# A change to a kernel

A Trainium2 kernel in Tile for eight cores. Each change is traced through the code before it is run; then its result is given, and at the end why.

## The inputs

From the reference program:

~~~python
kernel_name = 'mk_flamingo_gated_d2_seqx_r8_1dc51c'
~~~

The reference program's inputs, by name, type and shape, before any split over the cores:

~~~text
x: bfloat16 [4, 256, 128]
ctx_1024: bfloat16 [4, 256, 128]
g_xattn: bfloat16 [2]
g_ffn: bfloat16 [2]
L0_xattn_Wq: bfloat16 [128, 128]
L0_xattn_Wk: bfloat16 [128, 128]
L0_xattn_Wv: bfloat16 [128, 128]
L0_xattn_gru_wih: bfloat16 [384, 128]
L0_xattn_gru_whh: bfloat16 [384, 128]
L0_xattn_gru_bih: bfloat16 [384]
L0_xattn_gru_bhh: bfloat16 [384]
L0_xattn_slot_norm_w: bfloat16 [128]
L0_xattn_input_norm_w: bfloat16 [128]
L0_ffn_gate_w: bfloat16 [8, 128]
L0_ffn_We: bfloat16 [8, 128, 128]
L1_xattn_Wq: bfloat16 [128, 64]
L1_xattn_bq: bfloat16 [64]
L1_xattn_Wk: bfloat16 [128, 64]
L1_xattn_bk: bfloat16 [64]
L1_xattn_Wv: bfloat16 [128, 64]
L1_xattn_bv: bfloat16 [64]
L1_xattn_Wo: bfloat16 [1024, 128]
L1_xattn_bo: bfloat16 [128]
L1_ffn_W1: bfloat16 [8, 128, 512]
L1_ffn_b1: bfloat16 [8, 512]
L1_ffn_W2: bfloat16 [8, 512, 128]
L1_ffn_b2: bfloat16 [8, 128]
L1_ffn_Wr: bfloat16 [128, 8]
L1_ffn_br: bfloat16 [8]
~~~

## The kernel

This version passes the check below.

~~~python
import concourse.bass as bass
from concourse import mybir
from concourse.masks import make_identity
F32 = mybir.dt.float32
BF = mybir.dt.bfloat16
ALU = mybir.AluOpType
AF = mybir.ActivationFunctionType
AX = mybir.AxisListType
def input_shard_spec():
    return {
        "x": (("core_a", "core_b"), None, None),
        "ctx_1024": (("core_a", "core_b"), None, None),
    }
def bf16_of(v):
    import ml_dtypes
    return float(ml_dtypes.bfloat16(v))
def kernel(tc, ins, outs):
    nc = tc.nc
    V, S, G, PE, SY = nc.vector, nc.scalar, nc.gpsimd, nc.tensor, nc.sync
    out = outs[0]
    with tc.sbuf_pool(name="sb", bufs=1) as sb, tc.psum_pool(name="ps", bufs=1) as ps:
        cnt = [0]
        def T(shape, dt=F32, name=None):
            cnt[0] += 1
            return sb.tile(shape, dt, name=name or f"t{cnt[0]}")
        def P(tag, shape=(128, 512), dt=F32):
            cnt[0] += 1
            return ps.tile(list(shape), dt, tag=tag, name=f"p{cnt[0]}")
        def row(name):
            return ins[name].rearrange("(o d) -> o d", o=1)
        def col(name):
            return ins[name].rearrange("(d o) -> d o", o=1)
        with tc.manual_schedule():
            xs = T([128, 2, 128], BF, "xs")
            cs = T([128, 2, 128], BF, "cs")
            wk = T([128, 128], BF, "wk")
            wq = T([128, 128], BF, "wq")
            wv = T([128, 128], BF, "wv")
            wih = T([128, 3, 128], BF, "wih")
            whh = T([128, 3, 128], BF, "whh")
            swb = T([128, 2], BF, "swb")
            bn = T([128, 128], BF, "bn")
            gt = T([128, 4], BF, "gt")
            gw = T([8, 128], BF, "gw")
            we = T([128, 8, 128], BF, "we")
            wq1 = T([128, 64], BF, "wq1")
            wk1 = T([128, 64], BF, "wk1")
            wv1 = T([128, 64], BF, "wv1")
            bqkv = T([64, 3], BF, "bqkv")
            wo = T([128, 8, 128], BF, "wo")
            bo0 = T([128, 128], BF, "bo0")
            wr = T([128, 8], BF, "wr")
            br0 = T([128, 8], BF, "br0")
            b14 = T([128, 8, 128], BF, "b14")
            b2 = T([128, 128], BF, "b2")
            w3b = T([128, 128], BF, "w3b")
            w1 = T([128, 8, 512], BF, "w1")
            w2 = T([128, 8, 4, 128], BF, "w2")
            zt = T([128, 256], BF, "zt")
            def warm(n, bank):
                p = P(bank, (128, 256))
                for _ in range(n):
                    PE.matmul(p[:], lhsT=zt[:, 0:128], rhs=zt[:], start=True, stop=True)
            stx = T([128, 9], F32, "stx")
            dum = T([128, 1], F32, "dum")
            dum2 = T([128, 1], F32, "dum2")
            ident = T([128, 128], BF, "ident")
            identf = T([128, 128], F32, "identf")
            mh = T([128, 4], F32, "mh")
            eps2 = T([128, 128], BF, "eps2")
            half0 = T([128, 128], BF, "half0")
            one0 = T([128, 128], BF, "one0")
            ones2 = T([128, 2], BF, "ones2")
            ghb = T([128, 384], BF, "ghb")
            blk = T([128, 4, 128], BF, "blk")
            ehi = bf16_of(1e-6)
            SY.dma_start(out=xs[:], in_=ins["x"][0].rearrange("(p t) d -> p t d", t=2))
            S.dma_start(out=cs[:], in_=ins["ctx_1024"][0].rearrange("(p t) d -> p t d", t=2))
            V.memset(zt[:], 0.0)
            V.memset(ident[:], 1.0)
            warm(1, "s0")
            halft = PE.snap((PE.partition_id() % 2) * 128)
            warm(6, "s0")
            halfv = V.snap(V.partition_id() % 2)
            G.affine_select(out=ident[:], in_=ident[:], compare_op=ALU.is_equal, fill=0.0, base=0, pattern=[[-1, 128]], channel_multiplier=1)
            G.memset(dum[:], 0.0)
            G.memset(mh[:], -0.5)
            G.dma_start(out=swb[:, 0:1], in_=col("L0_xattn_slot_norm_w"))
            SY.dma_start(out=wk[:], in_=ins["L0_xattn_Wk"][:, :])
            S.dma_start(out=wq[:], in_=ins["L0_xattn_Wq"][:, :])
            SY.dma_start(out=swb[:, 1:2], in_=col("L0_xattn_input_norm_w"))
            S.dma_start(out=wv[:], in_=ins["L0_xattn_Wv"][:, :])
            SY.dma_start(out=wih[:], in_=ins["L0_xattn_gru_wih"].rearrange("(t p) d -> p t d", p=128))
            G.dma_start(out=whh[:], in_=ins["L0_xattn_gru_whh"].rearrange("(t p) d -> p t d", p=128))
            S.activation(dum2[:], dum[:], AF.Exp)
            V.memset(ghb[:], 0.0)
            SY.dma_start(out=ghb[0:1, 0:256], in_=row("L0_xattn_gru_bih")[:, 0:256])
            SY.dma_start(out=ghb[32:33, :], in_=row("L0_xattn_gru_bhh"))
            SY.dma_start(out=bn[:], in_=row("L0_xattn_gru_bih")[:, 256:384].broadcast_to([128, 128]))
            SY.dma_start(out=gt[:, 0:2], in_=row("g_xattn").broadcast_to([128, 2]))
            SY.dma_start(out=gt[:, 2:4], in_=row("g_ffn").broadcast_to([128, 2]))
            SY.dma_start(out=we[:], in_=ins["L0_ffn_We"].rearrange("e d m -> d e m"))
            SY.dma_start(out=gw[:], in_=ins["L0_ffn_gate_w"][:, :])
            for i, (w, b) in enumerate((("q", wq1), ("k", wk1), ("v", wv1))):
                SY.dma_start(out=b[:], in_=ins["L1_xattn_W" + w][:, :])
                SY.dma_start(out=bqkv[:, i : i + 1], in_=col("L1_xattn_b" + w))
            SY.dma_start(out=wo[:], in_=ins["L1_xattn_Wo"].rearrange("(j p) d -> p j d", p=128))
            SY.dma_start(out=wr[:], in_=ins["L1_ffn_Wr"][:, :])
            def rpow(o, i):
                n = i.shape[1]
                G.tensor_tensor(o, i, mh[:, 0:n], op=ALU.pow)
            st = T([128, 2, 6], F32, "st")
            mv = T([128, 2, 2], F32, "mv")
            junk = T([128, 256], F32, "junk")
            pv = T([128, 6], F32, "pv")
            pr = T([128, 6], F32, "pr")
            xc = T([128, 2, 128], BF, "xc")
            xcT = T([128, 256], BF, "xcT")
            ctxT = T([128, 256], BF, "ctxT")
            swf = T([128, 2], F32, "swf")
            cen = T([128, 128], BF, "cen")
            m1 = T([128, 128], BF, "m1")
            g = T([128, 256], BF, "g")
            ctxw = T([128, 256], BF, "ctxw")
            wvT = T([128, 128], BF, "wvT")
            vcT = T([128, 256], BF, "vcT")
            wihT = T([128, 384], BF, "wihT")
            vp = T([128, 2, 384], BF, "vp")
            whhT = T([128, 384], BF, "whhT")
            dr = T([128, 2, 128], BF, "dr")
            th = T([128, 4], F32, "th")
            thh = T([128, 2], F32, "thh")
            zc = T([128, 128], BF, "zc")
            Hs = [T([128, 2, 132], F32, f"H{i}") for i in range(3)]
            H = Hs[0][:, :, 0:128]
            sqj = T([128, 132], F32, "sqj")
            HT = T([128, 256], BF, "HT0")
            hh = T([128, 2, 128], F32, "hh")
            for t in range(2):
                V.bn_stats(st[:, t, :], xs[:, t, :])
            pc = P("t0", (128, 2, 128), BF)
            for t in range(2):
                PE.transpose(pc[:, t, :], cs[:, t, :], ident[:])
            for t in range(2):
                V.bn_aggr(mv[:, t, :], st[:, t, :])
            def ttr_c(t):
                V.tensor_tensor_reduce(out=junk[:, t * 128 : t * 128 + 128], in0=cs[:, t, :], in1=cs[:, t, :], scale=1 / 128, scalar=1e-6, op0=ALU.mult, op1=ALU.add, accum_out=pv[:, 4 + t : 5 + t])
            V.tensor_scalar(xc[:, 0, :], xs[:, 0, :], mv[:, 0, 0:1], None, op0=ALU.subtract)
            V.tensor_scalar(pv[:, 0:2], mv[:, :, 1], 1.0 + 1e-6, 1e-11, op0=ALU.mult, op1=ALU.add)
            V.tensor_scalar(pv[:, 2:4], mv[:, :, 1], 0.25, 0.25e-5, op0=ALU.mult, op1=ALU.add)
            G.memset(ones2[:], 1.0)
            rpow(pr[:, 0:4], pv[:, 0:4])
            V.tensor_scalar(xc[:, 1, :], xs[:, 1, :], mv[:, 1, 0:1], None, op0=ALU.subtract)
            ttr_c(0)
            V.tensor_copy(swf[:, 1:2], swb[:, 1:2])
            V.tensor_scalar(ctxw[:], pc[:].rearrange("p a b -> p (a b)"), swf[:, 1:2], None, op0=ALU.mult)
            ttr_c(1)
            V.tensor_scalar(swf[:, 0:1], swb[:, 0:1], 128.0 ** -0.5, None, op0=ALU.mult)
            rpow(pr[:, 4:6], pv[:, 4:6])
            warm(2, "s0")
            pm = P("a0", (128, 128))
            PE.matmul(pm[:], lhsT=wk[:], rhs=wq[:], start=True, stop=True)
            S.copy(m1[:], pm[:])
            S.copy(identf[:], ident[:])
            px = P("t1", (128, 2, 128), BF)
            for t in range(2):
                PE.transpose(px[:, t, :], xc[:, t, :], ident[:])
            S.copy(ctxT[:], pc[:].rearrange("p a b -> p (a b)"))
            V.tensor_copy(xcT[:], px[:].rearrange("p a b -> p (a b)"))
            warm(2, "s0")
            pg = []
            for mt in range(2):
                p = P(("a1", "s1")[mt], (128, 128))
                PE.matmul(p[:], lhsT=m1[:], rhs=ctxw[:, mt * 128 : mt * 128 + 128], start=True, stop=True)
                pg.append(p)
            pwv = P("g0", (128, 128), BF)
            PE.transpose(pwv[:], wv[:], ident[:])
            def row_bcast(rs, tag):
                rp = P(tag, (128, 256))
                for t in range(2):
                    PE.transpose(rp[:, t * 128 : t * 128 + 128], rs[:, t : t + 1].to_broadcast([128, 128]), identf[:])
                return rp
            rp = row_bcast(pr, "g1")
            S.activation(g[:, 0:128], pg[0][:], AF.Copy, scale=swf[:, 0:1])
            S.copy(wvT[:], pwv[:])
            rbc = T([128, 256], F32, "rbc0")
            S.copy(rbc[:], rp[:])
            V.tensor_scalar(g[:, 128:256], pg[1][:], swf[:, 0:1], None, op0=ALU.mult)
            def scores(HT, halves):
                sp = [P(("g" if halves else "s") + str(i), (128, 256)) for i in range(2)]
                if halves:
                    for k in range(2):
                        for mt in range(2):
                            PE.matmul(sp[mt][:, k * 128 : k * 128 + 128], lhsT=g[:, mt * 128 : mt * 128 + 128], rhs=HT[:, k * 128 : k * 128 + 128], start=True, stop=True)
                else:
                    for mt in range(2):
                        PE.matmul(sp[mt][:], lhsT=g[:, mt * 128 : mt * 128 + 128], rhs=HT[:], start=True, stop=True)
                return sp
            for t in range(2):
                V.tensor_scalar(dr[:, t, :], ident[:], pr[:, 2 + t : 3 + t], None, op0=ALU.mult)
            sp = scores(xcT, False)
            pvc = P("a1", (128, 256))
            PE.matmul(pvc[:], lhsT=wvT[:], rhs=ctxw[:], start=True, stop=True)
            ph = P("t1", (128, 2, 128))
            for t in range(2):
                PE.matmul(ph[:, t, :], lhsT=xc[:, t, :], rhs=dr[:, t, :], start=True, stop=True)
            pw = P("a0", (128, 2, 128), BF)
            for t in range(2):
                PE.transpose(pw[:, t, :], wih[:, t, :], ident[:])
            pwn = P("g1", (128, 128), BF)
            PE.transpose(pwn[:], wih[:, 2, :], ident[:])
            S.copy(vcT[:], pvc[:])
            S.copy(HT[:], ph[:].rearrange("p a b -> p (a b)"))
            S.copy(wihT[:, 256:384], pwn[:])
            S.activation(wihT[:, 0:256], pw[:].rearrange("p a b -> p (a b)"), AF.Copy, scale=0.5)
            pwh = P("g0", (128, 3, 128), BF)
            for t in range(3):
                PE.transpose(pwh[:, t, :], whh[:, t, :], ident[:])
            for t in range(2):
                G.tensor_scalar(H[:, t, :], xc[:, t, :], pr[:, 2 + t : 3 + t], 0.0, op0=ALU.mult, op1=ALU.add)
            G.tensor_scalar(hh[:], H, 0.5, 0.0, op0=ALU.mult, op1=ALU.add)
            G.tensor_scalar(cen[:], ident[:], 1.0, -1.0 / 128, op0=ALU.mult, op1=ALU.add)
            G.memset(half0[:], 0.0)
            G.memset(eps2[:], 0.0)
            G.memset(half0[0:1, :], 0.5)
            G.memset(half0[32:33, :], 0.5)
            G.memset(eps2[0:1, :], ehi)
            G.memset(eps2[32:33, :], 1e-6 - ehi)
            G.memset(one0[:], 0.0)
            G.memset(one0[0:1, :], 1.0)
            G.memset(bo0[:], 0.0)
            G.memset(br0[:], 0.0)
            G.memset(b14[:], 0.0)
            for i in (1, 2):
                G.memset(Hs[i][:, 0, 128:129], (128 * 4e-6) ** 0.5)
            G.memset(b2[:], 0.0)
            G.memset(stx[:, 6:8], 0.0)
            G.memset(stx[:, 8:9], 128e-5)
            G.memset(w3b[:], 0.0)
            SY.dma_start(out=bo0[0:1, :], in_=row("L1_xattn_bo"))
            SY.dma_start(out=br0[0:1, :], in_=row("L1_ffn_br"))
            SY.dma_start(out=b14[0:4, :, :], in_=ins["L1_ffn_b1"].rearrange("e (c h) -> c e h", c=4))
            SY.dma_start(out=b2[0:8, :], in_=ins["L1_ffn_b2"][:, :])
            SY.dma_start(out=w1[:], in_=ins["L1_ffn_W1"].rearrange("e d h -> d e h"))
            SY.dma_start(out=w2[:], in_=ins["L1_ffn_W2"].rearrange("e (c p) d -> p e c d", p=128))
            W = {}
            gs = T([8, 1], F32, "gs")
            ident2 = T([128, 64], BF, "ident2")
            W["ident2"] = ident2
            def late_small():
                G.tensor_tensor(ident2[:], ident[:, 0:64], ident[:, 64:128], op=ALU.add)
            def late_pool():
                bf32 = T([64, 3])
                G.tensor_copy(bf32[:], bqkv[:])
                G.tensor_scalar(thh[:, 0:1], th[:, 0:1], 0.25, 0.0, op0=ALU.mult, op1=ALU.add)
                G.tensor_scalar(thh[:, 1:2], th[:, 0:1], -0.5, 0.0, op0=ALU.mult, op1=ALU.add)
                bqb = T([64, 128], BF, "bqb")
                G.tensor_scalar(bqb[:], bqkv[:, 0:1].to_broadcast([64, 128]), 0.125, 0.0, op0=ALU.mult, op1=ALU.add)
                W["bf32"], W["bqb"] = bf32, bqb
                late_small()
            def late_small2():
                gwc = T([8, 128])
                V.scalar_tensor_tensor(gwc[:], gs[:, 0:1].to_broadcast([8, 128]), -1.0 / 128, gw[:], op0=ALU.mult, op1=ALU.add)
                W["gwc"] = gwc
            wec = T([128, 8, 128], BF, "wec")
            wecf = wec[:].rearrange("p e m -> p (e m)")
            W["wecf"] = wecf
            def late_g0():
                wef = we[:].rearrange("p e m -> p (e m)")
                W["pe"] = [P(f"a{i}") for i in range(2)]
                for i in range(2):
                    if i == 1:
                        yield
                    PE.matmul(W["pe"][i][:], lhsT=cen[:], rhs=wef[:, i * 512 : i * 512 + 512], start=True, stop=True)
            def late_e0(pvp):
                V.tensor_copy(wecf[:, 0:512], W["pe"][0][:])
                V.tensor_scalar(vp[:, 0, :], pvp[0][:], pr[:, 4:5], None, op0=ALU.mult)
                S.activation(vp[:, 1, :], pvp[1][:], AF.Copy, scale=pr[:, 5:6])
            def late_g1():
                pk = P("a0")
                for i, w in enumerate((wk1, wv1)):
                    PE.matmul(pk[0:64, i * 256 : i * 256 + 256], lhsT=w[:], rhs=ctxT[:], start=True, stop=True)
                yield
                po = P("a1")
                PE.matmul(po[:, 0:8], lhsT=W["gwc"][:], rhs=identf[0:8, 0:8], start=True, stop=True)
                PE.matmul(po[0:64, 256:384], lhsT=wq1[:], rhs=ident[:], start=True, stop=True)
                for j in range(8):
                    PE.matmul(po[0:64, 128:256], lhsT=W["ident2"][:], rhs=wo[:, j, :], start=j == 0, stop=j == 7)
                W["pk"], W["po"] = pk, po
            kT = T([64, 256], BF, "kT")
            vT = T([64, 256], BF, "vT")
            gwT = T([128, 8], F32, "gwT")
            wos = T([64, 128], BF, "wos")
            wqT = T([64, 128], BF, "wqT")
            ak = T([128, 256], BF, "ak")
            bqk = T([128, 256], F32, "bqk")
            v1 = T([128, 2, 128], BF, "v1")
            def late_kv(i, dst):
                S.activation(dst[:], W["pk"][0:64, i * 256 : i * 256 + 256], AF.Identity, bias=W["bf32"][:, i + 1 : i + 2])
            def late_e1():
                po = W["po"]
                late_kv(0, kT)
                qs = T([64, 1])
                V.tensor_reduce(qs[:], po[0:64, 256:384], axis=AX.X, op=ALU.add)
                V.tensor_copy(gwT[:], po[:, 0:8])
                V.tensor_scalar(qs[:], qs[:], 1.0 / 128, None, op0=ALU.mult)
                V.tensor_copy(wos[:], po[0:64, 128:256])
                V.tensor_scalar(wqT[:], po[0:64, 256:384], qs[:, 0:1], 0.125, op0=ALU.subtract, op1=ALU.mult)
            def late_g2():
                pa = P("a0", (128, 2, 256))
                PE.matmul(pa[:, 0, :], lhsT=wqT[:], rhs=kT[:], start=True, stop=True)
                PE.matmul(pa[:, 1, :], lhsT=W["bqb"][:], rhs=kT[:], start=True, stop=True)
                yield
                pb = P("a1", (128, 2, 128))
                for t in range(2):
                    PE.matmul(pb[:, t, :], lhsT=one0[:], rhs=bo0[:], start=True, stop=False)
                    PE.matmul(pb[:, t, :], lhsT=vT[:, t * 128 : t * 128 + 128], rhs=wos[:], start=False, stop=True)
                W["pa"], W["pb"] = pa, pb
            def late_e2():
                S.copy(ak[:], W["pa"][:, 0, :])
                S.copy(bqk[:], W["pa"][:, 1, :])
                S.copy(v1[:], W["pb"][:])
            x1 = T([128, 128], F32, "x1")
            xown = T([128, 128], F32, "xown")
            hx = T([128, 128], F32, "hx")
            rs = None
            for it in range(3):
                last = it == 2
                tiles = [0] if last else [0, 1]
                nt = len(tiles)
                if it > 0:
                    ss = T([128, 2], F32, f"ss{it}")
                    rs = T([128, 2], F32, f"rs{it}")
                    S.activation(sqj[:, 0:129], Hs[it][:, 0, 0:129], AF.Square, scale=128.0 ** -0.5, accum_out=ss[:, 0:1])
                    V.tensor_tensor_reduce(out=junk[:, 0:128], in0=H[:, 1, :], in1=H[:, 1, :], scale=1 / 128, scalar=4e-6, op0=ALU.mult, op1=ALU.add, accum_out=ss[:, 1:2])
                    G.memset(sqj[:, 0:1], 0.0)
                    rpow(rs[:], ss[:])
                    if not last:
                        G.tensor_scalar(hh[:], H, 0.5, 0.0, op0=ALU.mult, op1=ALU.add)
                        late_pool()
                    HT = T([128, 256], BF, f"HT{it}")
                    for t in range(2):
                        p = P(f"t{t}", (128, 128))
                        PE.transpose(p[:], H[:, t, :], identf[:])
                        S.copy(HT[:, t * 128 : t * 128 + 128], p[:])
                    scp = scores(HT, True)
                    sp = [T([128, 256], F32, f"sp{it}{i}") for i in range(2)]
                    for i in range(2):
                        S.copy(sp[i][:], scp[i][:])
                    if it == 1:
                        late_e0(pvp)
                    else:
                        Hown = T([128, 128], F32, "Hown")
                        V.tensor_copy(Hown[:], H[:, bass.ds(halfv, 1), :].rearrange("p a b -> p (a b)"))
                        V.tensor_copy(xown[:], xs[:, bass.ds(halfv, 1), :].rearrange("p a b -> p (a b)"))
                        V.tensor_scalar(hx[:], Hown[:], thh[:, 0:1], None, op0=ALU.mult)
                        late_e1()
                    V.tensor_copy(junk[:, 0:1], sp[0][:, 0:1])
                    warm((3, 2, 0)[it], "t1")
                    rbc = row_bcast(rs, "t0")
                def own(ap, t):
                    return ap[:, bass.ds(halft, 128)] if last else ap[:, t * 128 : t * 128 + 128]
                ssb = T([128, 2, 256], F32, f"ssb{it}")
                E = T([128, 2, 256], BF, f"E{it}")
                sm = T([128, 2], F32, f"sm{it}")
                rb = T([128, 2], BF, f"rb{it}")
                mx = T([128, 2], F32, f"mx{it}")
                nmx = T([128, 2], F32, f"nmx{it}")
                v2 = T([128, 2, 384], BF, f"v2{it}")
                for mt in range(2):
                    V.tensor_tensor_reduce(out=ssb[:, mt, :], in0=sp[mt][:], in1=rbc[:], scale=pr[:, 4 + mt : 5 + mt], scalar=-3.0e38, op0=ALU.mult, op1=ALU.max, accum_out=mx[:, mt : mt + 1])
                    if mt == 0 and it > 0:
                        S.mul(nmx[:, 0:1], mx[:, 0:1], -1.0)
                    else:
                        V.tensor_scalar(nmx[:, mt : mt + 1], mx[:, mt : mt + 1], -1.0, None, op0=ALU.mult)
                    S.activation(E[:, mt, :], ssb[:, mt, :], AF.Exp, bias=nmx[:, mt : mt + 1], accum_out=sm[:, mt : mt + 1])
                if it == 1:
                    V.tensor_reduce(gs[:], gw[:], axis=AX.X, op=ALU.add)
                if it == 0:
                    S.activation(th[:], gt[:], AF.Tanh)
                    V.tensor_scalar(whhT[:], pwh[:].rearrange("p a b -> p (a b)"), 0.25, None, op0=ALU.mult)
                    pvp = []
                    for t in range(2):
                        p = P(f"s{t}", (128, 384))
                        PE.matmul(p[:], lhsT=vcT[:, t * 128 : t * 128 + 128], rhs=wihT[:], start=True, stop=True)
                        pvp.append(p)
                ghp = []
                for t in tiles:
                    p = P("a1" if last else f"a{t}", (128, 384))
                    PE.matmul(p[:], lhsT=half0[:], rhs=ghb[:], start=True, stop=False)
                    ghp.append(p)
                for t in tiles:
                    PE.matmul(ghp[t][:], lhsT=own(HT, t), rhs=whhT[:], start=False, stop=True)
                if it == 0:
                    gxp = [[(P(f"g{t}", (128, 256)), 0, 256)] for t in tiles]
                else:
                    gxp = [[(P(f"{b}{t}", (128, 128)), k * 128, k * 128 + 128) for k, b in enumerate("gs")] for t in tiles]
                def gate_in(t, k):
                    if it == 0:
                        return gxp[t][0][0][:, k * 128 : k * 128 + 128]
                    return gxp[t][k][0][:]
                den = P("t0", (128, 2))
                PE.matmul(den[:], lhsT=eps2[:], rhs=ones2[:], start=True, stop=False)
                if it > 0:
                    warm(5, "t1")
                ghz = T([128, 2, 256], BF, f"ghz{it}")
                ghn = T([128, 2, 128], BF, f"ghn{it}")
                def gh_evict():
                    for t in tiles:
                        S.copy(ghz[:, t, :], ghp[t][:, 0:256])
                    for t in tiles:
                        S.copy(ghn[:, t, :], ghp[t][:, 256:384])
                    if last:
                        late_kv(1, vT)
                rd = T([128, 2], F32, f"rd{it}")
                dd = T([128, 2, 128], BF, f"dd{it}")
                def dens(mt):
                    for t in tiles:
                        PE.matmul(den[:, t : t + 1], lhsT=own(E[:, mt, :], t), rhs=rb[:, mt : mt + 1], start=False, stop=mt == 1 and t == tiles[-1])
                gxn = {}
                def gxn_mm(t):
                    gxn[t] = P(("t1", "t0")[t], (128, 128))
                    PE.matmul(gxn[t][:], lhsT=dd[:, t, :], rhs=bn[:], start=True, stop=False)
                    PE.matmul(gxn[t][:], lhsT=dd[:, t, :], rhs=ghn[:, t, :], start=False, stop=False)
                    for mt in range(2):
                        PE.matmul(gxn[t][:], lhsT=own(E[:, mt, :], t), rhs=v2[:, mt, 256:384], start=False, stop=False)
                rbf = T([128, 2], F32, f"rbf{it}")
                for mt in range(2):
                    if it == 0:
                        V.reciprocal(rbf[:, mt : mt + 1], sm[:, mt : mt + 1])
                    with nc.allow_low_precision(reason="bf16 matmul operand"):
                        V.reciprocal(rb[:, mt : mt + 1], sm[:, mt : mt + 1])
                    if it == 0 and mt == 0:
                        rcb = T([128, 1], F32, "rcb")
                        V.tensor_tensor(rcb[:], pr[:, 4:5], rbf[:, 0:1], op=ALU.mult)
                        S.activation(v2[:, 0, 0:256], pvp[0][:, 0:256], AF.Copy, scale=rcb[:, 0:1])
                        V.tensor_copy(junk[:, 0:1], pvp[1][:, 0:1])
                    elif it == 0:
                        V.tensor_scalar(v2[:, mt, 0:256], pvp[mt][:, 0:256], pr[:, 4 + mt : 5 + mt], rbf[:, mt : mt + 1], op0=ALU.mult, op1=ALU.mult)
                    else:
                        V.tensor_scalar(v2[:, mt, :], vp[:, mt, :], rb[:, mt : mt + 1], None, op0=ALU.mult)
                gh_evict()
                dens(0)
                dens(1)
                for t in tiles:
                    V.tensor_scalar(dd[:, t, :], ident[:], den[:, t : t + 1], None, op0=ALU.mult)
                    if t == 0:
                        V.reciprocal(rd[:, 0:nt], den[:, 0:nt])
                    for o, a, b in gxp[t]:
                        PE.matmul(o[:], lhsT=own(E[:, 0, :], t), rhs=v2[:, 0, a:b], start=True, stop=False)
                for t in tiles:
                    for o, a, b in gxp[t]:
                        PE.matmul(o[:], lhsT=own(E[:, 1, :], t), rhs=v2[:, 1, a:b], start=False, stop=False)
                    for o, a, b in gxp[t]:
                        PE.matmul(o[:], lhsT=dd[:, t, :], rhs=ghz[:, t, a:b], start=False, stop=True)
                if it == 0:
                    for mt in range(2):
                        V.tensor_scalar(v2[:, mt, 256:384], pvp[mt][:, 256:384], pr[:, 4 + mt : 5 + mt], rbf[:, mt : mt + 1], op0=ALU.mult, op1=ALU.mult)
                for t in tiles:
                    gxn_mm(t)
                if it == 1:
                    late_small2()
                late = (late_g0, late_g1, late_g2)[it]()
                if last:
                    next(late)
                tz = T([128, 2, 256], F32, f"tz{it}")
                tr = T([128, 2, 128], BF, f"tr{it}")
                zH = T([128, 2, 128], F32, f"zH{it}")
                zz = T([128, 2, 128], F32, f"zz{it}")
                nn = T([128, 2, 128], BF, f"nn{it}")
                zn = T([128, 2, 128], BF, f"zn{it}")
                tt = T([128, 2, 128], BF, f"tt{it}")
                mm = T([128, 2, 128], BF, f"mm{it}")
                for k in range(2):
                    for t in tiles:
                        sl = slice(k * 128, k * 128 + 128)
                        S.activation((tr[:, t, :], tz[:, t, sl])[k], gate_in(t, k), AF.Tanh, scale=rd[:, t : t + 1])
                for t in tiles:
                    V.tensor_tensor(tt[:, t, :], tr[:, t, :], ghn[:, t, :], op=ALU.mult)
                for t in tiles:
                    PE.matmul(gxn[t][:], lhsT=dd[:, t, :], rhs=tt[:, t, :], start=False, stop=True)
                    S.activation(nn[:, t, :], gxn[t][:], AF.Tanh, scale=rd[:, t : t + 1])
                for _ in late:
                    pass
                if it == 0:
                    S.copy(wecf[:, 512:1024], W["pe"][1][:])
                if last:
                    late_e2()
                    V.scalar_tensor_tensor(zz[:, 0, :], tz[:, 0, 128:256], 1.0, hx[:], op0=ALU.add, op1=ALU.mult)
                    V.tensor_scalar(zc[:], tz[:, 0, 128:256], 1.0, thh[:, 1:2], op0=ALU.subtract, op1=ALU.mult)
                    V.tensor_tensor(zH[:, 0, :], zz[:, 0, :], xown[:], op=ALU.add)
                    V.tensor_tensor(mm[:, 0, :], zc[:], nn[:, 0, :], op=ALU.mult)
                    px1 = P("s1", (128, 128))
                    PE.matmul(px1[:], lhsT=zH[:, 0, :], rhs=identf[:], start=True, stop=False)
                    PE.matmul(px1[:], lhsT=mm[:, 0, :], rhs=ident[:], start=False, stop=True)
                    V.tensor_tensor(x1[:], mm[:, 0, :], zH[:, 0, :], op=ALU.add)
                else:
                    G.tensor_scalar(zn[:, 1, :], tz[:, 1, 128:256], 1.0, -1.0, op0=ALU.mult, op1=ALU.add)
                    V.tensor_scalar(zn[:, 0, :], tz[:, 0, 128:256], 1.0, None, op0=ALU.subtract)
                    for t in tiles:
                        V.scalar_tensor_tensor(zH[:, t, :], tz[:, t, 128:256], 1.0, hh[:, t, :], op0=ALU.add, op1=ALU.mult)
                    Hn = Hs[it + 1][:, :, 0:128]
                    for t in tiles:
                        V.tensor_tensor(mm[:, t, :], zn[:, t, :], nn[:, t, :], op=ALU.mult)
                        if t == 0:
                            V.tensor_copy(junk[:, 0:1], zn[:, 1, 0:1])
                    for t in tiles:
                        V.tensor_tensor(Hn[:, t, :], zH[:, t, :], mm[:, t, :], op=ALU.subtract)
                    H = Hn
                    if it == 0:
                        G.memset(blk[:], 1.0)
                    if it == 1:
                        G.affine_select(out=blk[:], in_=blk[:], compare_op=ALU.is_equal, fill=0.0, base=0, pattern=[[-1, 4], [0, 128]], channel_multiplier=1)
            ec = T([128, 1], F32, "ec")
            G.memset(ec[:], 2.718281828459045)
            blkf = blk[:].rearrange("p c t -> p (c t)")
            def stats(x, name):
                mv = T([128, 2], F32, name + "m")
                r = T([128, 1], F32, name + "r")
                V.bn_stats(stx[:, 0:6], x[:])
                V.bn_aggr(mv[:], stx[:])
                rpow(r[:], mv[:, 1:2])
                return mv[:, 0:1], r
            p = px1
            warm(3, "s0")
            _, r1 = stats(x1, "l1")
            f1 = T([128, 1], F32, "f1")
            G.tensor_tensor(f1[:], r1[:], th[:, 2:3], op=ALU.mult)
            x1Tf = T([128, 128], F32, "x1Tf")
            S.copy(x1Tf[:], p[:])
            x1Tb = T([128, 128], BF, "x1Tb")
            S.copy(x1Tb[:], p[:])
            lgp = P("t1", (128, 8))
            PE.matmul(lgp[:], lhsT=x1Tf[:], rhs=gwT[:], start=True, stop=True)
            yp = []
            cuts = ((0, 256, "g0"), (256, 640, "g1"), (640, 1024, "s0"))
            for a, b, tag in cuts:
                p = P(tag)
                PE.matmul(p[:, 0 : b - a], lhsT=x1Tb[:], rhs=wecf[:, a:b], start=True, stop=True)
                yp.append(p)
            ys = T([128, 8, 128], BF, "ys")
            ysf = ys[:].rearrange("p e m -> p (e m)")
            m8 = T([128, 8], F32, "m8")
            d0 = T([128, 8], F32, "d0")
            e0 = T([128, 8], F32, "e0")
            me = T([128, 8], F32, "me")
            sw0 = T([128, 1], F32, "sw0")
            V.max(m8[:], lgp[:])
            V.tensor_scalar(d0[:], lgp[:], m8[:, 0:1], None, op0=ALU.subtract)
            S.copy(ysf[:, 0:256], yp[0][:, 0:256])
            S.copy(dum2[:], r1[:])
            S.activation(e0[:], d0[:], AF.Exp, scale=r1[:, 0:1])
            V.tensor_copy(ysf[:, 256:640], yp[1][:, 0:384])
            V.scalar_tensor_tensor(me[:], lgp[:], m8[:, 1:2], e0[:], op0=ALU.is_ge, op1=ALU.mult, accum_out=sw0[:])
            S.copy(ysf[:, 640:1024], yp[2][:, 0:384])
            warm(6, "a0")
            dg = T([128, 8, 128], BF, "dg")
            p = P("t0", (128, 128))
            rw0 = T([128, 1], F32, "rw0")
            for e in (0, 4, 1, 2, 5, 3, 6, 7):
                if e == 3:
                    V.reciprocal(rw0[:], sw0[:])
                if e < 4:
                    V.tensor_scalar(dg[:, e, :], ident[:], me[:, e : e + 1], None, op0=ALU.mult)
                elif e < 6:
                    G.tensor_scalar(dg[:, e, :], ident[:], me[:, e : e + 1], 0.0, op0=ALU.mult, op1=ALU.add)
                else:
                    S.activation(dg[:, e, :], ident[:], AF.Copy, scale=me[:, e : e + 1])
            for i, e in enumerate((0, 6, 1, 4, 2, 7, 5, 3)):
                PE.matmul(p[:], lhsT=dg[:, e, :], rhs=ys[:, e, :], start=i == 0, stop=i == 7)
            fac0 = T([128, 1], F32, "fac0")
            V.tensor_tensor(fac0[:], rw0[:], f1[:], op=ALU.mult)
            x2 = T([128, 128], F32, "x2")
            V.scalar_tensor_tensor(x2[:], p[:], fac0[:, 0:1], x1[:], op0=ALU.mult, op1=ALU.add)
            warm(2, "a0")
            p = P("t0", (128, 128))
            PE.transpose(p[:], x2[:], identf[:])
            warm(2, "a0")
            _, r2v = stats(x2, "l2")
            x2T = T([128, 128], BF, "x2T")
            S.copy(x2T[:], p[:])
            p = P("s0", (128, 256))
            PE.matmul(p[:], lhsT=x2T[:], rhs=ak[:], start=True, stop=True)
            pw1 = P("a1")
            PE.matmul(pw1[:], lhsT=cen[:], rhs=w1[:, 0, :], start=True, stop=True)
            w1c = T([128, 512], BF, "w1c")
            pb1 = P("g1", (128, 1))
            PE.matmul(pb1[:], lhsT=b14[:, 7, :], rhs=ident[:, 3:4], start=True, stop=True)
            S.copy(w1c[:], pw1[:])
            b17 = T([128, 1], F32, "b17")
            S.copy(b17[:], pb1[:])
            warm(8, "a0")
            s2 = T([128, 256], F32, "s2")
            V.scalar_tensor_tensor(s2[:], p[:], r2v[:, 0:1], bqk[:], op0=ALU.mult, op1=ALU.add)
            nm2 = T([128, 1], F32, "nm2")
            V.tensor_reduce(nm2[:], s2[:], axis=AX.X, op=ALU.max, negate=True)
            pb = T([128, 2, 128], BF, "pb")
            sm2 = T([128, 1], F32, "sm2")
            S.activation(pb[:].rearrange("p a b -> p (a b)"), s2[:], AF.Exp, bias=nm2[:, 0:1], accum_out=sm2[:])
            dum3 = T([128, 1], F32, "dum3")
            S.activation(dum3[:], sm2[:], AF.Gelu)
            pT = T([128, 256], BF, "pT")
            ap_ = P("s1", (128, 128))
            pps = [P(f"t{i}", (128, 128), BF) for i in range(2)]
            for t in range(2):
                PE.transpose(pps[t][:], pb[:, t, :], ident[:])
            hps = {}
            def hbias(e, tag):
                hps[e] = P(tag)
                n = 384 if e == 7 else 512
                PE.matmul(hps[e][:, 0:n], lhsT=b14[:, e, :], rhs=blkf[:, 0:n], start=True, stop=False)
            hbias(0, "a0")
            ra = T([128, 1], F32, "ra")
            V.reciprocal(ra[:], sm2[:])
            for t in range(2):
                V.tensor_copy(pT[:, t * 128 : t * 128 + 128], pps[t][:])
                PE.matmul(ap_[:], lhsT=pT[:, t * 128 : t * 128 + 128], rhs=v1[:, t, :], start=t == 0, stop=t == 1)
            V.tensor_tensor(ra[:], ra[:], th[:, 1:2], op=ALU.mult)
            x3 = T([128, 128], F32, "x3")
            V.scalar_tensor_tensor(x3[:], ap_[:], ra[:, 0:1], x2[:], op0=ALU.mult, op1=ALU.add)
            hbias(1, "a1")
            hbias(2, "g0")
            p3 = P("t0", (128, 128))
            PE.transpose(p3[:], x3[:], identf[:])
            x3T = T([128, 128], BF, "x3T")
            S.copy(x3T[:], p3[:])
            hbias(3, "g1")
            hbias(4, "s0")
            pg0 = [P(f"t{k}", (128, 256)) for k in range(2)]
            for k in range(2):
                PE.matmul(pg0[k][:], lhsT=x3T[:], rhs=w1c[:, k * 256 : k * 256 + 256], start=True, stop=True)
            g0 = [T([128, 2, 128], BF, f"g0h{k}") for k in range(2)]
            S.copy(g0[0][:].rearrange("p a b -> p (a b)"), pg0[0][:])
            hbias(5, "s1")
            m3v, r3 = stats(x3, "l3")
            xc3 = T([128, 128], BF, "xc3")
            V.tensor_scalar(xc3[:], x3[:], m3v, None, op0=ALU.subtract)
            dr3 = T([128, 128], BF, "dr3")
            V.tensor_scalar(dr3[:], ident[:], r3[:, 0:1], None, op0=ALU.mult)
            V.tensor_copy(g0[1][:].rearrange("p a b -> p (a b)"), pg0[1][:])
            p = P("t0", (128, 128))
            PE.matmul(p[:], lhsT=xc3[:], rhs=dr3[:], start=True, stop=True)
            for c in range(4):
                PE.matmul(hps[0][:, c * 128 : c * 128 + 128], lhsT=g0[c // 2][:, c % 2, :], rhs=dr3[:], start=False, stop=c == 3)
            hbias(6, "t1")
            xnT = T([128, 128], BF, "xnT")
            S.copy(xnT[:], p[:])
            lg2 = P("t0", (128, 8))
            def up(e):
                for c in range(4):
                    PE.matmul(hps[e][:, c * 128 : c * 128 + 128], lhsT=w1[:, e, c * 128 : c * 128 + 128], rhs=xnT[:], start=e == 7 and c == 3, stop=c == 3 or (e == 7 and c == 2))
            hTs = {}
            def gelu(e, *cuts):
                if e not in hTs:
                    hTs[e] = T([128, 512], BF, f"hT{e}")
                for a, b in cuts or ((0, 512),):
                    S.activation(hTs[e][:, a:b], hps[e][:, a:b], AF.Gelu, **({"bias": b17[:, 0:1]} if (e, a) == (7, 384) else {}))
            n8 = T([128, 8], F32, "n8")
            d2 = T([128, 1], F32, "d2")
            ed = T([128, 1], F32, "ed")
            k1 = T([128, 8], F32, "k1")
            k2 = T([128, 8], F32, "k2")
            mg = T([128, 8], F32, "mg")
            sw = T([128, 1], F32, "sw")
            rw = T([128, 1], F32, "rw")
            w3 = T([128, 8], F32, "w3")
            w3T = T([128, 128], BF, "w3T")
            gelu(0)
            PE.matmul(lg2[:], lhsT=one0[:], rhs=br0[:], start=True, stop=False)
            PE.matmul(lg2[:], lhsT=xnT[:], rhs=wr[:], start=False, stop=True)
            V.max(n8[:], lg2[:])
            V.tensor_tensor(d2[:], n8[:, 1:2], n8[:, 0:1], op=ALU.subtract)
            G.tensor_tensor(ed[:], ec[:], d2[:], op=ALU.pow)
            V.tensor_scalar(k1[:], lg2[:], n8[:, 0:1], None, op0=ALU.is_ge)
            V.scalar_tensor_tensor(k2[:], lg2[:], n8[:, 1:2], k1[:], op0=ALU.is_ge, op1=ALU.subtract)
            V.scalar_tensor_tensor(mg[:], k2[:], ed[:, 0:1], k1[:], op0=ALU.mult, op1=ALU.add, accum_out=sw[:])
            V.reciprocal(rw[:], sw[:])
            G.tensor_copy(w3b[:, 0:8], mg[:])
            V.tensor_scalar(w3[:], mg[:], rw[:, 0:1], th[:, 3:4], op0=ALU.mult, op1=ALU.mult)
            V.tensor_tensor(rw[:], rw[:], th[:, 3:4], op=ALU.mult)
            ytiles = {}
            def y(e, tag):
                ytiles[e] = P(tag, (128, 128))
                for c in range(4):
                    PE.matmul(ytiles[e][:], lhsT=hTs[e][:, c * 128 : c * 128 + 128], rhs=w2[:, e, c, :], start=c == 0, stop=c == 3)
            acc = {0: x3, 1: None}
            def accum(e):
                a = T([128, 128], F32 if e < 6 else BF, f"x4_{e}")
                k = e % 2
                if acc[k] is None:
                    V.tensor_scalar(a[:], ytiles[e][:], w3[:, e : e + 1], None, op0=ALU.mult)
                else:
                    V.scalar_tensor_tensor(a[:], ytiles[e][:], w3[:, e : e + 1], acc[k][:], op0=ALU.mult, op1=ALU.add)
                acc[k] = a
            up(1)
            gelu(1)
            up(2)
            gelu(2)
            y(0, "a0")
            accum(0)
            up(3)
            gelu(3)
            hbias(7, "t0")
            up(4)
            gelu(4)
            y(1, "a1")
            accum(1)
            up(5)
            pw3 = P("g0", (128, 128), BF)
            PE.transpose(pw3[:], w3b[:], ident[:])
            S.copy(w3T[:], pw3[:])
            gelu(5)
            up(6)
            gelu(6)
            y(2, "g1")
            pb2 = P("g0", (128, 128))
            PE.matmul(pb2[:], lhsT=w3T[:], rhs=b2[:], start=True, stop=True)
            a = T([128, 128], F32, "x4_b")
            V.scalar_tensor_tensor(a[:], pb2[:], rw[:, 0:1], acc[1][:], op0=ALU.mult, op1=ALU.add)
            acc[1] = a
            accum(2)
            up(7)
            gelu(7, (0, 384), (384, 512))
            for e, tag in ((3, "a0"), (4, "s0"), (5, "s1"), (6, "t1"), (7, "a1")):
                y(e, tag)
                accum(e)
            x4 = T([128, 128], BF, "x4")
            V.tensor_tensor(x4[:], acc[0][:], acc[1][:], op=ALU.add)
        every = [sb.tile([32, 8, 128], BF, name=f"every{i}") for i in range(4)]
        with tc.collective(replica_groups=[list(range(8))], shared_outs=[e[:] for e in every], sems=4) as cc:
            for i in range(4):
                cc.remote_dma_broadcast_einops(every[i][:], x4[i * 32 : i * 32 + 32, :], remote_sem=cc.sems[i], repeat="R p f -> S p R f")
            for i in range(4):
                cc.wait_inc(cc.sems[i], 16, acquire=[every[i][:]])
        for i in range(4):
            (SY, G, S, SY)[i].dma_start(out=out[:, i * 64 : i * 64 + 64, :].rearrange("b (p h) f -> p b h f", h=2), in_=every[i][:].rearrange("p (b h) f -> p b h f", h=2))
~~~

## The check

Each version is built for the chip and then run in the instruction-level simulator with its race detector on. The run must end, and the outputs must be finite and agree with the reference within bounds. A version can fail by a data race, a semaphore race, a deadlock, NaN or inf, wrong values, a read of memory that it has not written, or a refusal by the build. The simulator fills memory that was never written with NaN and refuses most reads of bytes that still belong to an earlier tile. Tile gives a tile its slot at its first write; tiles of one tag take their slots in the order in which the code first writes them, while other ready work may be reordered; a deadlock over slots is found when the kernel is built.

## Change 1, to the kernel above

~~~diff
--- before.py
+++ after.py
@@ -275,7 +275,6 @@
             def late_e0(pvp):
                 V.tensor_copy(wecf[:, 0:512], W["pe"][0][:])
                 V.tensor_scalar(vp[:, 0, :], pvp[0][:], pr[:, 4:5], None, op0=ALU.mult)
-                S.activation(vp[:, 1, :], pvp[1][:], AF.Copy, scale=pr[:, 5:6])
             def late_g1():
                 pk = P("a0")
                 for i, w in enumerate((wk1, wv1)):
@@ -299,7 +298,6 @@
                 S.activation(dst[:], W["pk"][0:64, i * 256 : i * 256 + 256], AF.Identity, bias=W["bf32"][:, i + 1 : i + 2])
             def late_e1():
                 po = W["po"]
-                late_kv(0, kT)
                 qs = T([64, 1])
                 V.tensor_reduce(qs[:], po[0:64, 256:384], axis=AX.X, op=ALU.add)
                 V.tensor_copy(gwT[:], po[:, 0:8])
@@ -346,7 +344,7 @@
                     scp = scores(HT, True)
                     sp = [T([128, 256], F32, f"sp{it}{i}") for i in range(2)]
                     for i in range(2):
-                        S.copy(sp[i][:], scp[i][:])
+                        S.activation(sp[i][:], scp[i][:], AF.Copy, scale=pr[:, 4 + i : 5 + i])
                     if it == 1:
                         late_e0(pvp)
                     else:
@@ -368,13 +366,14 @@
                 nmx = T([128, 2], F32, f"nmx{it}")
                 v2 = T([128, 2, 384], BF, f"v2{it}")
                 for mt in range(2):
-                    V.tensor_tensor_reduce(out=ssb[:, mt, :], in0=sp[mt][:], in1=rbc[:], scale=pr[:, 4 + mt : 5 + mt], scalar=-3.0e38, op0=ALU.mult, op1=ALU.max, accum_out=mx[:, mt : mt + 1])
+                    V.tensor_tensor_reduce(out=ssb[:, mt, :], in0=sp[mt][:], in1=rbc[:], scale=1.0 if it else pr[:, 4 + mt : 5 + mt], scalar=-3.0e38, op0=ALU.mult, op1=ALU.max, accum_out=mx[:, mt : mt + 1])
                     if mt == 0 and it > 0:
                         S.mul(nmx[:, 0:1], mx[:, 0:1], -1.0)
                     else:
                         V.tensor_scalar(nmx[:, mt : mt + 1], mx[:, mt : mt + 1], -1.0, None, op0=ALU.mult)
                     S.activation(E[:, mt, :], ssb[:, mt, :], AF.Exp, bias=nmx[:, mt : mt + 1], accum_out=sm[:, mt : mt + 1])
                 if it == 1:
+                    S.activation(vp[:, 1, :], pvp[1][:], AF.Copy, scale=pr[:, 5:6])
                     V.tensor_reduce(gs[:], gw[:], axis=AX.X, op=ALU.add)
                 if it == 0:
                     S.activation(th[:], gt[:], AF.Tanh)
@@ -411,7 +410,7 @@
                     for t in tiles:
                         S.copy(ghn[:, t, :], ghp[t][:, 256:384])
                     if last:
-                        late_kv(1, vT)
+                        late_kv(0, kT)
                 rd = T([128, 2], F32, f"rd{it}")
                 dd = T([128, 2, 128], BF, f"dd{it}")
                 def dens(mt):
@@ -475,6 +474,8 @@
                     for t in tiles:
                         sl = slice(k * 128, k * 128 + 128)
                         S.activation((tr[:, t, :], tz[:, t, sl])[k], gate_in(t, k), AF.Tanh, scale=rd[:, t : t + 1])
+                if last:
+                    late_kv(1, vT)
                 for t in tiles:
                     V.tensor_tensor(tt[:, t, :], tr[:, t, :], ghn[:, t, :], op=ALU.mult)
                 for t in tiles:
~~~

### Trace

1. The diff, in order.
 - `late_e0` loses the ACT write of `vp[:, 1, :]` from `pvp[1]` (tag s1).
 - `late_e1` loses `late_kv(0, kT)`, an ACT read of `pk` (tag a0).
 - The score copies become `AF.Copy` with a `[128,1]` scale from `pr[:, 4+i]`.
 - `tensor_tensor_reduce` takes scale 1.0 for trips 1 and 2.
 - The `vp[:, 1, :]` write returns at `it == 1`, after the Exp loop.
 - `gh_evict` on the last trip writes `kT` instead of `vT`.
 - `late_kv(1, vT)` now follows the gate Tanh loop on the last trip.

2. Score scaling. Trip 0 has `sp` as the raw PSUM scores and keeps `pr[:, 4 + mt : 5 + mt]`. Trips 1 and 2 write `sp[i]` as score times `pr[:, 4+i]`, then multiply by `rbc` and 1.0. The index `i` is the context half `mt`, so the product is the same apart from one fp32 rounding. `pr[:, 4:6]` comes from the second `rpow`, before trip 0. The Trainium skill's ScalarE page allows a `[128,1]` pointer scale, and `S.activation(g[:, 0:128], pg[0][:], AF.Copy, scale=swf[:, 0:1])` has the same form. An immediate reduce scale also stands in `ttr_c`. The only other reader of `sp[0]` is a copy into `junk`. Values hold.

3. Does any read of `vp[:, 1, :]` come before its new write? At trip 1 the readers are `V.tensor_scalar(v2[:, mt, :], vp[:, mt, :], ...)`, written below the Exp loop and so below the new line. Trip 2 reads later still. The source `pvp[1]` holds tag s1 from trip 0. Trip 1's scores use g0 and g1; its transposes, broadcast and warm-ups use t0 and t1. The next s1 tile is `gxp[1][1]`, first written after `dens`, below the new read. The name `pvp` is still bound from trip 0. Closed in order.

4. Who writes `kT` before its first read? Trip 2 calls `gh_evict()` before `dens`; `next(late)` then issues `PE.matmul(pa[:, 0, :], lhsT=wqT[:], rhs=kT[:], ...)`. The write is earlier in code, so the read depends on it. `W["pk"]` was filled at the end of trip 1 and `bf32` in `late_pool` of trip 1.

5. Who writes `vT` before its first read? `pb` reads it after the yield, in `for _ in late: pass`. That stands below the gate Tanh loop and below the new `late_kv(1, vT)`. Closed.

6. Tag a0 on trip 2, one slot. `pk` was written in trip 1. `ghp` of trip 2 uses a1, after `po`'s readers in `late_e1`. Then `pa = P("a0")` is first written at `next(late)`. The last read of `pk` is now `late_kv(1, vT)`, below that write in code. Is this a cycle? `pa` must wait for the release of `pk`, which depends on every accessor, the later ACT read included.

7. Following ACT on trip 2: `gh_evict` copies `ghz` and `ghn`, then writes `kT`; two Tanh instructions follow; then `vT`. The copies need `ghp`; the Tanh instructions need the two gate groups of `gxp` and `rd`. Those matmuls stand before `next(late)` on PE, as do the `gxn_mm` matmuls. `rd` and `dd` come from VectorE and `den`, also earlier. Nothing up to `vT` needs `pa`. So PE halts at `pa`, ACT finishes `vT`, `pk` is released and `pa` runs. The wait graph has no cycle.

8. One doubt remains. Inside `tc.manual_schedule()` the slot of `pa` is asked for before the last reader of `pk` in code order. With one ordered list across engines the build would stop here; with order kept per engine it proceeds. The printed lines do not settle this. The stated slot rule fixes the order of first writes within a tag and lets other ready work go ahead; the ACT read is such work.

9. PSUM collisions: `late_kv(1, vT)` reads bank a0 while PE could only write `pa` there, and that write waits for the release. Other PE work then is in g, s and t banks.

10. Weighing. Steps 2 to 5 close on values and order. The riskiest access is the late read of `pk` against `pa` in a0; ACT's path to it holds no dependence on `pa`, so the per-engine order resolves. The forecast is a pass, with a slot deadlock at the build as the main alternative.

Verdict before the run: it passes the check (chance of passing: 55 in 100).

### Result

The version passed the check.

## Why change 1 passed

A near version read memory that it had not written, or went out of bounds:

~~~text
concourse.bass_interp.WorkerFailure: Worker process crashed during simulation: 1 (exit code 1), 2 (exit code 1), 3 (exit code 1), 4 (exit code 1), 5 (exit code 1), 6 (exit code 1), 7 (exit code 1), 8 (exit code 1)
Worker 1 raised RuntimeError: Attempt to read data for sbuf tensor vp_200 (id: 60) accessed memory that's uninitialized
(The other workers' errors are in this exception's `raised`, and on stderr.)
~~~

From that version to this one:

~~~diff
--- before.py
+++ after.py
@@ -374,4 +374,5 @@
                     S.activation(E[:, mt, :], ssb[:, mt, :], AF.Exp, bias=nmx[:, mt : mt + 1], accum_out=sm[:, mt : mt + 1])
                 if it == 1:
+                    S.activation(vp[:, 1, :], pvp[1][:], AF.Copy, scale=pr[:, 5:6])
                     V.tensor_reduce(gs[:], gw[:], axis=AX.X, op=ALU.add)
                 if it == 0:
@@ -405,6 +406,4 @@
                 ghn = T([128, 2, 128], BF, f"ghn{it}")
                 def gh_evict():
-                    if it == 1:
-                        S.activation(vp[:, 1, :], pvp[1][:], AF.Copy, scale=pr[:, 5:6])
                     for t in tiles:
                         S.copy(ghz[:, t, :], ghp[t][:, 0:256])
~~~

The riskiest move is the write of `vp[:, 1, :]`, taken out of `late_e0` and put under `if it == 1:` after the Exp loop. It holds because the new `S.activation(vp[:, 1, :], pvp[1][:], AF.Copy, scale=pr[:, 5:6])` stands before the loop holding `V.tensor_scalar(v2[:, mt, :], vp[:, mt, :], ...)`, and before the next s1 tile, `gxp[1][1]`, is written.

The near version had that same activation inside `gh_evict`, which is called only after the `v2` loop. Its trip-1 read of `vp[:, 1, :]` therefore came first in the code, with no earlier write to depend on. The message, "sbuf tensor vp_200 ... accessed memory that's uninitialized", names the tensor; the reading instruction is that `v2` product with `mt` equal to 1, since no other line reads `vp` and `late_e0` writes its slice 0. The deciding rule is Tile's: a read depends on writes traced before it, so a write placed later in the code cannot feed it. That the memory check refuses such a read is shown by the message.

The other moves keep the same order: `kT` is written in `gh_evict()` before `next(late)` reads it, and `vT` before `for _ in late: pass`. The slot wait of `pa` behind `late_kv(1, vT)` forms no cycle, since that ACT read needs nothing from `pa`.

The trace in hindsight. Step 3 decided it: it put the new `vp` write ahead of the `v2` reads, the place where the near version failed, and of the next s1 tile. Step 8 left open whether slot order inside `tc.manual_schedule()` follows one list or each engine; the pass shows that this build accepts `pa` being first written, in code order, ahead of the last read of `pk`. Steps 6 and 7 gave the sound reason, that ACT reaches `vT` without needing `pa`. Step 9 rests on the same slot release. The pass in the simulator settles nothing about bank timing on the chip.

To carry over. When a tile's write is moved to a later helper or branch, find the first read of each of its slices in code order and check that the write still stands above it, and that the slot wait of the next tile of its PSUM source's tag forms no cycle with it.
